# A change to a kernel

A Trainium2 kernel in raw Bass. Each change is traced through the code before it is run; then its result is given, and at the end why.

## The inputs

From the reference program:

~~~python
kernel_name = 'mk_decoder_preln_d1_seqx_r4_e64f81'
~~~

The reference program's inputs, by name, type and shape:

~~~text
x: float32 [8, 256, 512]
ctx_2048: float32 [8, 256, 512]
L0_attn_Wq: float32 [512, 512]
L0_attn_Wk: float32 [512, 128]
L0_attn_Wv: float32 [512, 128]
L0_attn_Wo: float32 [512, 512]
L0_xattn_ssm_kernel: float32 [32, 512]
L0_xattn_D: float32 [32]
L0_ffn_w_gate: float32 [2048, 512]
L0_ffn_w_up: float32 [2048, 512]
L0_ffn_w_down: float32 [512, 2048]
L0_ffn_subln_weight: float32 [2048]
~~~

## The kernel

This version passes the check below. Parts that the changes do not touch are left out, as marked.

~~~python
from contextlib import ExitStack
import concourse.bass as bass
from concourse import mybir
ALU = mybir.AluOpType
ACT = mybir.ActivationFunctionType
AX = mybir.AxisListType
BF16 = mybir.dt.bfloat16
F32 = mybir.dt.float32
F32R = mybir.dt.float32r
I32 = mybir.dt.int32
P = 128
B, T, C = 8, 256, 512
TT = T // P
CK = C // P
HKV, G, DH = 4, 4, 32
HQ = HKV * G
NV = TT * HKV
H2, HD = 32, 8
L = C
LB = L // P
# ... lines 21 to 25 left out
KROW = 640
FF = 2048
# ... lines 28 to 33 stand in the diff
class Signal:
    def __init__(self, sem, per):
        self.sem, self.per = sem, per
    def at(self, turn, n):
        return turn * self.per + n
def wait(eng, signal, turn, n):
    eng.wait_ge(signal.sem, signal.at(turn, n))
# ... lines 41 to 46 left out
def attention(nc, ctx, m, x, xt, ctxt, wq, wv, wo, ssm, dskip, wall, krows):
    def sb(name, shape, dt=F32):
        return ctx.enter_context(nc.sbuf_tensor(name, shape, dt))
    def sig(name, per=1):
        return Signal(ctx.enter_context(nc.semaphore(name)), per)
    NH = HKV + HQ
    wq_s, wv_s, wo_s = sb("wq_s", [P, CK, C]), sb("wv_s", [P, CK, P]), sb("wo_s", [P, CK, C])
    stats, mv = sb("stats", [P, TT, 6]), sb("mv", [P, TT, 2])
# ... lines 55 to 73 left out
    half = sb("half", [P, TT])
    wsum, wrec = sb("wsum", [P, 3]), sb("wrec", [P, 3])
    kp, dk = sb("kp", [H2, KROW]), sb("dk", [H2, 1])
    wst = m.wst
    SB, MB, OB, TB = m.ps[:, 0:2, :], m.ps[:, 2:4, :], m.ps[:, 4:6, :], m.ps[:, 6:8, :]
# ... lines 79 to 87 left out
    c_ident, c_half, c_ones, c_pad, c_kp = (sig(n) for n in ("c_ident", "c_half", "c_ones", "c_pad", "c_kp"))
# ... lines 89 to 98 left out
    d_ws = [sig("d_ws0"), sig("d_ws1")]
    s_abs = sig("s_abs", 2)
# ... lines 101 to 158 left out
    def _(pe):
        def column_sums(bank, w, done):
            for k in range(CK):
                mm = pe.matmul(bank, m.ones[:], w[:, k, :], start=(k == 0), stop=(k == CK - 1))
            mm.then_inc(done.sem, 1)
        def v(i, t, rows=xt_s):
# ... lines 165 to 173 left out
        def q(i, t, k, rows=xt_s):
# ... lines 175 to 178 left out
        def q_transpose(i, after=True):
# ... lines 180 to 204 left out
        def q2_transpose(i, t, has_next=True):
# ... lines 206 to 212 left out
            for k in range(CK):
                mm = pe.transpose(TB[:, t, k * P:(k + 1) * P], xn2[:, t, k * P:(k + 1) * P], m.ident[:])
            mm.then_inc(s_q2t.sem, 1)
        def sum_weights(i, gp, has_prev):
# ... lines 217 to 219 left out
            for kv in range(HKV):
                mm = pe.matmul(weight_bank[gp][kv * DH:(kv + 1) * DH, :], m.ones[:, 0:DH], pts[:, (gp * HKV + kv) % 6, :],
                               start=True, stop=True)
            mm.then_inc(s_den.sem, 1)
        def sum_values(i, gp, s, has_prev):
# ... lines 225 to 230 left out
            for kv in range(HKV):
                mm = pe.matmul(value_bank[gp][kv * DH:(kv + 1) * DH, :], vo[:, s, kv * DH:(kv + 1) * DH],
# ... lines 233 to 235 left out
        def project(i, k):
            wait(pe, s_y, i, max(k, 1))
            for t in range(TT):
                mm = pe.matmul(OB[:, t, :], yt[:, k, t * P:(t + 1) * P], wo_s[:, k, :],
# ... lines 240 to 242 left out
        def turn(i, has_prev=True, has_next=True):
# ... lines 244 to 294 left out
        q_transpose(0, after=False)
# ... lines 296 to 298 left out
        turn(0, has_prev=False)
# ... lines 300 to 306 left out
        convolutions(pe, m, 0).then_inc(m.s_conv.sem, 1)
# ... lines 308 to 311 left out
    def _(act):
# ... lines 313 to 320 left out
        def v_copy(i, first=False):
            if not first:
                wait(act, s_vo, i - 1, 1)
            act.copy(vn.rearrange("p t n -> p (t n)"), v).then_inc(s_vn.sem, 1)
# ... lines 325 to 337 stand in the diff
                         ).then_inc(s_kx.sem, 1)
        def exponential(i, n):
# ... lines 340 to 344 left out
            act.activation(pt[:, s, kv, gp * C:(gp + 1) * C], SB[:, n % 2, :],
                           ACT.Exp, scale=kscale[:, c:c + 1]).then_inc(s_e.sem, 1)
        def q2_out(i, t):
            wait(act, s_q2t, i, t + 1)
            act.copy(m.qo.rearrange("p l b n -> p l (b n)")[:, :, bass.ds(i * T + t * P, P)],
                     TB[:, t, :].rearrange("p (k t) -> p k t", k=CK)).then_inc(s_q2e.sem, 1)
        def project(i, has_prev):
            for t in range(TT):
                wait(act, s_wo, i, t + 1)
                if t == 0 and has_prev:
                    wait(act, s_sso, i - 1, 2)
                elif t == 1:
# ... lines 357 to 367 stand in the diff
            if has_next:
                if has_prev:
# ... lines 370 to 383 left out
            if has_next:
                q_square(i + 1, 1)
            for n in range(11, 16):
# ... lines 387 to 398 stand in the diff
        v_copy(0, first=True)
        for t in range(TT):
            q_square(0, t)
        qk_out(0)
        turn(0, has_prev=False)
# ... lines 404 to 410 left out
    def _(dve):
        def row(i, t):
            return m.x[:, bass.ds(t * B + i, 1), :].rearrange("p o c -> p (o c)")
        def layer_norm_stats(i, stats, mv, ve, bn, agg, var):
            apart(dve)
            for t in range(TT):
                nc.vector.bn_stats(stats[:, t, :], row(i, t)).then_inc(bn.sem, 1)
            for t in range(TT):
                wait(dve, bn, i, t + 1)
                apart(dve)
                nc.vector.bn_aggr(mv[:, t, :], stats[:, t, :]).then_inc(agg.sem, 1)
            wait(dve, agg, i, 2)
            nc.vector.tensor_scalar(ve[:], mv[:, :, 1], LN_EPS, None, ALU.add).then_inc(var.sem, 1)
        def rows_var(i, first=False):
            if not first:
                wait(dve, s_rs1, i - 1, 1)
            layer_norm_stats(i, stats, mv, ve1, s_bn1, s_mv1, s_ve1)
            nc.vector.tensor_scalar(ev1[:], mv[:, :, 1], LN_EPS, RMS_EPS, ALU.add, ALU.mult).then_inc(s_ev1.sem, 1)
# ... lines 429 to 438 left out
        def qk_sums(i, t, after=False):
# ... lines 440 to 469 left out
        def k_scales(i, first=False):
# ... lines 471 to 506 left out
        def weight_sums():
            dve.wait_ge(s_abs.sem, WCH)
            nc.vector.tensor_reduce(wsum[:], m.wabs.rearrange("p (w k) -> p w k", w=3), AX.X, ALU.add
                                    ).then_inc(c_sum.sem, 1)
# ... lines 511 to 518 left out
        def turn(i, has_prev=True, has_next=True, more=True, older=True):
# ... lines 520 to 555 left out
        rows_var(0, first=True)
# ... lines 557 to 561 left out
        k_scales(0, first=True)
# ... lines 563 to 571 left out
        turn(0, has_prev=False, older=False)
        turn(1, older=False)
# ... lines 574 to 580 left out
    def _(pool):
        def power(out, var, signal_in, signal_out, i):
            wait(pool, signal_in, i, 1)
            nc.gpsimd.tensor_tensor(out[:], var[:], half[:], ALU.pow).then_inc(signal_out.sem, 1)
        def values(i, first=False):
# ... lines 586 to 600 left out
        def turn(i, has_prev=True, has_next=True):
            if has_prev:
                power(ro, ve3, s_ve3, s_ro, i - 1)
            add_weights(i, 0, has_prev)
            if has_prev:
                power(rs4, ve4, s_ve4, s_rs4, i - 1)
            for n in range(1, 2 * HKV):
                add_weights(i, n, has_prev)
            if has_next:
                power(rs1, ve1, s_ve1, s_rs1, i + 1)
                values(i + 1)
# ... lines 612 to 617 left out
        values(0, first=True)
        turn(0, has_prev=False)
# ... lines 620 to 629 left out
def load_toeplitz(eng, m, krows, h, r):
    eng.dma_start(m.toep[r][:], bass.AP(krows.tensor, h * KROW, [[1, P], [1, L]])).then_inc(m.d_toep[r].sem, 16)
# ... lines 632 to 636 left out
def context_products(nc, m, r, first):
    c, kv = m.ctx[r][:], m.kv[r].rearrange("p l (b s) -> p (l b) s", s=PAIRS)
    n = HD // 2 - first
    whole = nc.gpsimd.tensor_tensor(window(kv, first, (PAIRS, LB * B), (1, n), (HD // 2, HD)),
                                    window(c, 0, (CW, LB * B), (0, n), (1, HD)),
                                    window(c, first, (CW, LB * B), (1, n), (1, HD)), ALU.mult)
# ... lines 643 to 650 stand in the diff
                           m.kv[r][:, lb - d, :].rearrange("p (b s) -> p b s", s=PAIRS),
                           start=(d == 0), stop=(d == lb))
    return mm
def convolve(nc, ctx, m, ctxt, wall, krows):
    def sb(name, shape, dt=F32):
        return ctx.enter_context(nc.sbuf_tensor(name, shape, dt))
    def sig(name, per=1):
        return Signal(ctx.enter_context(nc.semaphore(name)), per)
    NB = LB * B
    wst = m.wst
    wt = m.wt.rearrange("p a (b n) -> p (a b) n", n=C)
    qo = m.qo.rearrange("p l b n -> p (l b) n")
# ... lines 663 to 666 left out
    s_ys, s_qd, s_z1, s_z2, s_red = (sig(n) for n in ("s_ys", "s_qd", "s_z1", "s_z2", "s_red"))
    s_sq = m.s_sq
    s_rnd, s_tern = sig("s_rnd"), sig("s_tern")
    m.s_z1, m.s_red, m.s_tern, m.ys = s_z1, s_red, s_tern, ys
    PR, H = H2 // 2, HD // 2
    def sums(r):
        return m.ps[:, LB * r:LB * (r + 1), :].rearrange("p l (b s) -> p (l b) s", s=WIDE)
    def multiply(dve, h, r):
        dve.wait_ge(s_ys.sem, h + 1)
        dve.wait_ge(s_qd.sem, h + 1)
        y, q = sums(r), qd[r][:]
        nc.vector.tensor_tensor(z[r][:, :, :, 0:H],
                                y[:, :, 0:H * HD].rearrange("p n (j d) -> p n j d", d=H),
                                window(q, 0, (2 * HD, NB), (1, HD), (1, H)), ALU.mult)
        nc.vector.tensor_tensor(z[r][:, :, :, H].rearrange("p n (a j) -> p n a j", j=H),
                                y[:, :, H * HD:PAIRS][:, :, None, :].broadcast_to([P, NB, 2, H]),
                                window(q, H, (2 * HD, NB), (H, 2), (1, H)), ALU.mult).then_inc(s_z1.sem, 1)
    def add_up(dve, h, r):
        dve.wait_ge(s_z1.sem, h + 1)
        dve.wait_ge(s_z2.sem, h + 1)
        apart(dve)
        nc.vector.tensor_reduce(qo[:, :, bass.ds(h * HD, HD)], z[r][:], AX.X, ALU.add).then_inc(s_red.sem, 1)
    def sync(sp):
        def toeplitz(i, r):
            sp.wait_ge(m.s_conv.sem, 2 * i + r - 1)
            load_toeplitz(sp, m, krows, 2 * i + r, r)
        def context(i, r):
            sp.wait_ge(m.s_kv.sem, 2 * i + r - 1)
            sp.wait_ge(s_sq.sem, 2 * i + r - 1)
            load_context(sp, m, ctxt, 2 * i + r, r)
        def weights(i, s, first=False):
            if not first:
# ... lines 699 to 707 stand in the diff
            weights(i, 0)
# ... lines 709 to 718 stand in the diff
            pool.wait_ge(s_qd.sem, h + 1)
            if not first:
                pool.wait_ge(s_red.sem, h - 1)
            nc.gpsimd.tensor_tensor(z[r][:, :, :, HD - SHIFTS:HD].rearrange("p n j s -> p n s j"),
                                    window(ys[r][:], SHIFTS - 1, (SHIFTS * EW, NB), (EW - 1, SHIFTS), (1, HD)),
                                    window(qd[r][:], HD - 1, (2 * HD, NB), (-1, SHIFTS), (1, HD)), ALU.mult
                                    ).then_inc(s_z2.sem, 1)
        def turn(i, r, first=False):
            h = 2 * i + r
            pool.wait_ge(m.s_conv.sem, h - 1)
            pool.wait_ge(m.d_ctx[r].sem, 16 * (i + 1))
            context_products(nc, m, r, 1).then_inc(m.s_kv.sem, 1)
# ... lines 731 to 752 stand in the diff
            if not first:
                act.wait_ge(s_z2.sem, h - 1)
            y = sums(r)[:, :, 0:H * HD].rearrange("p n (i d) -> p n d i", d=H)[:, :, 1:H, :]
            act.copy(ys[r][:, :, :, SHIFTS:SHIFTS + HD], y)
            act.copy(ys[r][:, :, :, 0:SHIFTS], y[:, :, :, HD - SHIFTS:HD]).then_inc(s_ys.sem, 1)
# ... lines 758 to 761 left out
        def double(h, r, first=False):
            if not first:
                act.wait_ge(s_z1.sem, h - 1)
# ... lines 765 to 767 left out
        def ternary(i, s):
            n = 3 * i + s
            act.wait_ge(d_wc[s].sem, (i + 1) * 16)
            apart(act)
            act.activation(wst[:, s, :], wst[:, s, :], ACT.Identity, bias=m.magic[:, 0:1],
                           scale=m.wscale[:, bass.ds(n, 1)]).then_inc(s_rnd.sem, 1)
            act.wait_ge(s_rnd.sem, n + 1)
            apart(act)
            act.activation(wt[:, bass.ds(n, 1), :].rearrange("p o n -> p (o n)"),
                           wst[:, s, :], ACT.Sign, bias=m.magic[:, 1:2]).then_inc(s_tern.sem, 1)
        def turn(i, first=False):
            for r in range(2):
                empty(2 * i + r, r, first)
                squares(2 * i + r + 2, r, i + 2)
                ternary(i, 2 * r)
                double(2 * i + r + 2, r)
                if r == 0:
                    ternary(i, 1)
        for r in range(2):
            double(r, r, first=True)
# ... lines 788 to 802 stand in the diff
                add_up(dve, 2 * i + r - 1, 1 - r)
    return sync, tensor, scalar, vector, gpsimd, multiply, add_up
def ffn(nc, ctx, m, g, out, multiply, add_up):
    def sb(name, shape, dt=F32):
        return ctx.enter_context(nc.sbuf_tensor(name, shape, dt))
    def two(name, shape, dt=F32):
        return [sb(f"{name}{r}", shape, dt) for r in range(2)]
    def sig(name, per=1):
        return Signal(ctx.enter_context(nc.semaphore("f_" + name)), per)
    IC = FF // C
    FK = FF // P
    gate_w, up_w = m.wt[:, 0:4, :], m.wt[:, 4:8, :]
    down_w = m.wt[:, 8:12, :].rearrange("p a (b n) -> p (a b) n", n=C)
# ... lines 816 to 822 stand in the diff
    st, mv, ve, rs = sb("st", [P, 6]), sb("mv3", [P, 2]), sb("ve", [P, 1]), sb("rs", [P, 1])
    xq32, xq = sb("xq32", [P, C])[:], two("xq", [P, C], BF16)
    mx, cl, rc, s127, cx, cx2 = (sb(n, [P, 1]) for n in ("mx", "cl", "rc", "s127", "cx", "cx2"))
    cf_all = sb("cf_all", [P, NT])
    xqt = two("xqt", [P, CK, P], BF16)
# ... lines 828 to 830 left out
    act_w = [m.big[:, 0:FF], m.big[:, FF:2 * FF]]
# ... lines 832 to 834 left out
    mb4 = sb("mb4", [P, IC])
    cc, sm, var, r4, cr, mb, bm, rb, qs = (sb(n, [P, 1]) for n in (
        "cc", "sm", "var", "r4", "cr", "mb", "bm", "rb", "qs"))
    fd = two("fd", [P, 1])
# ... lines 839 to 851 stand in the diff
    s_a32, s_a8, s_dn, s_fin = (sig(n) for n in ("a32", "a8", "dn", "fin"))
    d_a8t, d_xqt = ([sig(f"d_{n}{r}") for r in range(2)] for n in ("a8t", "xqt"))
    d_place = sig("d_place", 16)
    s_half, s_turned14, s_out14, s_scaled15, s_int_act, s_int_pool, s_turned15, s_even15, s_odd15 = (
        sig(n) for n in ("half14", "turned14", "out14", "scaled15", "int_act", "int_pool", "turned15", "even15",
                         "odd15"))
# ... lines 858 to 864 stand in the diff
        turn(4, 0, pair=2)
        turn(5, 1, pair=2, stores=1)
        with fori(3, NT // 2 - 1) as i:
            for r in range(2):
                turn(2 * i + r, r, pair=i, stores=i - 2 + r)
        turn(NT - 2, 0, pair=NT // 2 - 1, stores=NT // 2 - 3, rows=False)
        turn(NT - 1, 1, pair=NT // 2 - 1, stores=NT // 2 - 2, rows=False, more=False)
    turned_a, turned_b = m.ps[:, 4, :].bitcast(BF16), m.ps[:, 6, :].bitcast(BF16)
    turned_14 = [turned_a, turned_b]
# ... lines 874 to 880 stand in the diff
            wait(sp, s_turned, t - 1, 1)
            place(t, half)
        def store(t, r, half=0):
            wait(sp, s_fin, t, 1)
            sp.dma_start(outv[bass.ds(t * TT - half * (NT - 1), 1)].rearrange("o p c -> (o p) c"), ot[r][:]
# ... lines 886 to 890 left out
        def turn_rows(t, r, first=False):
            if not first:
                wait(sp, s_u, t - 2, IC)
                apart(sp)
# ... lines 895 to 906 stand in the diff
        turn_act(0, 0)
        turn_rows(3, 1)
# ... lines 909 to 913 left out
        sp.wait_ge(m.s_red.sem, H2)
# ... lines 915 to 928 left out
        for t in range(11, NT - 1):
# ... lines 930 to 932 left out
            turn_rows(t + 1, (t + 1) % 2)
            store(t - 3, (t + 1) % 2, 1)
        turn_act(NT - 3, 1)
        for t in range(NT - 4, NT):
# ... lines 937 to 943 stand in the diff
                wait(pe, s_x2, t - 1, 1)
# ... lines 945 to 955 stand in the diff
                pe.wait_ge(m.s_tern.sem, PIECES)
            else:
                wait(pe, s_fin, t - 1, 1)
            for k in range(FK):
# ... lines 960 to 969 stand in the diff
                elif after:
                    wait(pe, s_a, t - 1, n + 3)
                for bank, wt, s in ((GB, gate_w, s_g), (UB, up_w, s_u)):
                    for k in range(CK):
# ... lines 974 to 991 stand in the diff
                mm = pe.transpose(turned_14[h][:, k * P:(k + 1) * P], act8[0][:, h * HF + k * P:h * HF + (k + 1) * P],
                                  identb[:])
            mm.then_inc(s_turned14.sem, 1)
        def last_turned(n):
            pe.wait_ge(s_int_act.sem if n % 2 == 0 else s_int_pool.sem, n // 2 + 1)
            for k in range(CK):
                mm = pe.transpose(turned_15[n][:, k * P:(k + 1) * P], act8[1][:, n * C + k * P:n * C + (k + 1) * P],
                                  identb[:])
            mm.then_inc(s_turned15.sem, 1)
        def last_down(bank, acts, n, done, count):
            pe.wait_ge(done.sem, count)
            for k in range(n * CK, (n + 1) * CK):
                mm = pe.matmul(bank, acts[:, k, :], down_w[:, k, :], start=(k == 0), stop=(k == FK - 1))
# ... lines 1005 to 1012 left out
        last_turned(3)
# ... lines 1014 to 1020 stand in the diff
            wait(act, s_rl, t, n + 1)
            act.activation(r2[n % 2][:], rl[n % 2][:], ACT.Square).then_inc(s_r2.sem, 1)
        def square(t, n, after=True):
            wait(act, s_a, t, n + 1)
            if n >= 1:
                wait(act, s_as, t, n)
            elif after:
# ... lines 1028 to 1036 stand in the diff
            act.activation(xq32, xn, ACT.Identity, bias=m.magic[:, 0:1], scale=s127[:]).then_inc(s_x32.sem, 1)
        def quantise(t, r):
            wait(act, s_qs, t, 1)
# ... lines 1040 to 1058 stand in the diff
            act.wait_ge(s_turned14.sem, h + 1)
            act.copy(act8t[0][:, h * FK // 2:(h + 1) * FK // 2, :].rearrange("p k t -> p (k t)"), turned_14[h]
# ... lines 1061 to 1069 left out
    def vector(dve):
        def row(t):
            return m.x[:, bass.ds(t, 1), :].rearrange("p o c -> p (o c)")
        def rows_x2(t, bank=TB):
            wait(dve, s_turned, t, 1)
            nc.vector.tensor_tensor(row(t), bank, row(t), ALU.add).then_inc(s_x2.sem, 1)
        def rows_stats(t):
            wait(dve, s_x2, t, 1)
            apart(dve)
            nc.vector.bn_stats(st[:], row(t)).then_inc(s_bn.sem, 1)
        def rows_mean(t):
            wait(dve, s_bn, t, 1)
            apart(dve)
            nc.vector.bn_aggr(mv[:], st[:]).then_inc(s_mv.sem, 1)
# ... lines 1084 to 1097 stand in the diff
            wait(dve, s_cl, t, 1)
            nc.vector.reciprocal(rc[:], cl[:]).then_inc(s_rc.sem, 1)
            nc.vector.tensor_scalar(cx[:], cl[:], 1.0 / 127.0, None, ALU.mult).then_inc(s_cx.sem, 1)
            wait(dve, s_rc, t, 1)
            nc.vector.tensor_scalar(s127[:], rc[:], 127.0, None, ALU.mult).then_inc(s_s127.sem, 1)
            wait(dve, s_cx, t, 1)
# ... lines 1104 to 1114 stand in the diff
            if n >= 2 or after:
                tp, np_ = (t, n - 1) if n >= 2 else (t - 1, n - 1 + IC)
                wait(dve, s_as, tp, np_)
                wait(dve, s_w, tp, np_)
            nc.vector.tensor_tensor(a[n % 2][:], UB[:, n % 2, :], r2[n % 2][:], ALU.mult).then_inc(s_a.sem, 1)
        def greatest(t, n, r):
            wait(dve, s_w, t, n + 1)
            nc.vector.tensor_reduce(mb4[:, n:n + 1], act_w[r][:, n * C:(n + 1) * C], AX.X, ALU.max,
                                    apply_absolute_value=True).then_inc(s_mb4.sem, 1)
        def scale(t, r):
            cf = cf_all[:, bass.ds(t, 1)]
            wait(dve, s_as, t, IC)
            nc.vector.tensor_reduce(sm[:], ss[:], AX.X, ALU.add).then_inc(s_sm.sem, 1)
            nc.vector.tensor_scalar(cc[:], cf, cf, 1.0 / FF, ALU.mult, ALU.mult).then_inc(s_cc.sem, 1)
            wait(dve, s_cc, t, 1)
            wait(dve, s_sm, t, 1)
            nc.vector.tensor_scalar(var[:], sm[:], cc[:], SUB_EPS, ALU.mult, ALU.add).then_inc(s_var.sem, 1)
            wait(dve, s_mb4, t, IC)
            nc.vector.tensor_reduce(mb[:], mb4[:], AX.X, ALU.max).then_inc(s_mb.sem, 1)
        def scale_b(t, r):
            cf = cf_all[:, bass.ds(t, 1)]
            wait(dve, s_r4, t, 1)
            nc.vector.tensor_scalar(cr[:], r4[:], cf, None, ALU.mult).then_inc(s_cr.sem, 1)
            wait(dve, s_mb, t, 1)
            wait(dve, s_cr, t, 1)
            nc.vector.tensor_scalar(bm[:], mb[:], cr[:], Q_EPS, ALU.mult, ALU.max).then_inc(s_bm.sem, 1)
# ... lines 1141 to 1143 left out
            nc.vector.tensor_scalar(qs[:], rb[:], cr[:], 127.0, ALU.mult, ALU.mult).then_inc(s_qs.sem, 1)
            nc.vector.tensor_scalar(fd[r][:], bm[:], m.wmean[:, 2:3], 1.0 / 127.0, ALU.mult, ALU.mult
                                    ).then_inc(s_fd.sem, 1)
        def final(t, r, stores, bank=DB):
            wait(dve, s_dn, t, 1)
            wait(dve, s_fd, t, 1)
            if some(stores):
# ... lines 1151 to 1185 stand in the diff
            greatest(t, 2, r)
        nc.vector.memset(half[:], -0.5).then_inc(c_half.sem, 1)
# ... lines 1188 to 1213 stand in the diff
        final(NT - 3, 1, NT // 2 - 2)
        scale_b(NT - 1, 1)
        dve.wait_ge(s_half.sem, 2)
        dve.wait_ge(s_qs.sem, NT)
        for n in range(IC):
            nc.vector.tensor_scalar(act32[:, n * C:(n + 1) * C], act_w[1][:, n * C:(n + 1) * C], qs[:], MAGIC,
                                    ALU.mult, ALU.add).then_inc(s_scaled15.sem, 1)
        for n in (0, 2):
            dve.wait_ge(s_turned15.sem, n + 1)
            nc.vector.tensor_copy(act8t[1][:, n * CK:(n + 1) * CK, :].rearrange("p k t -> p (k t)"), turned_15[n]
# ... lines 1224 to 1236 stand in the diff
            if after:
                wait(pool, s_dn, t - 2, 1)
            apart(pool)
            nc.gpsimd.tensor_scalar(act8[r][:], act32, 1.0, -MAGIC, ALU.mult, ALU.add).then_inc(s_a8.sem, 1)
        def rows_integers(t, r, stored):
            wait(pool, s_x32, t, 1)
            if some(stored):
                pool.wait_ge(d_xqt[r].sem, stored * 16)
# ... lines 1245 to 1270 stand in the diff
                                    ).then_inc(done.sem, 1)
        wait(pool, s_a32, NT - 2, 1)
# ... lines 1273 to 1282 left out
def decoder_layer(nc, x, xt, ctxt, wq, wv, wo, ssm, dskip, wall, g, out):
    krows = nc.dram_tensor("krows", (H2, KROW), F32, kind="Internal").ap()
    with ExitStack() as ctx:
        def sb(name, shape, dt=F32):
            return ctx.enter_context(nc.sbuf_tensor(name, shape, dt))
        m = Memory()
        m.x = sb("x_all", [P, NT, C])
        m.qo = sb("qo", [P, LB, B, T])
        m.big = sb("big", [P, 8192])[:]
        m.ident, m.ones = sb("ident", [P, P]), sb("ones", [P, P])
        m.magic = sb("magic", [P, 2])
        m.wabs, m.wscale, m.wmean = sb("wabs", [P, WCH]), sb("wscale", [P, PIECES]), sb("wmean", [P, 3])
        m.ps = ctx.enter_context(nc.psum_tensor("ps", [P, 8, 512], F32))
# ... lines 1296 to 1300 left out
        m.s_kv, m.s_sq, m.s_conv = (Signal(ctx.enter_context(nc.semaphore(n)), 1) for n in ("s_kv", "s_csq", "s_conv"))
        with ExitStack() as stage:
            m.wst = stage.enter_context(nc.sbuf_tensor("wst", [P, 2, FF], F32))
            attention(nc, stage, m, x, xt, ctxt, wq, wv, wo, ssm, dskip, wall, krows)
        m.wt = sb("wt", [P, WCH, FF], BF16)
        m.wst = sb("wst2", [P, 4, C])
        conv_sync, conv_tensor, conv_scalar, conv_vector, conv_gpsimd, multiply, add_up = convolve(
            nc, ctx, m, ctxt, wall, krows)
        ffn_sync, ffn_tensor, ffn_scalar, ffn_vector, ffn_gpsimd = ffn(nc, ctx, m, g, out, multiply, add_up)
# ... lines 1310 to 1333 stand in the diff
    from concourse.bass_utils import run_bass_kernel_spmd
    f = {k: np.ascontiguousarray(v) for k, v in inputs.items()}
# ... lines 1336 to 1356 left out
~~~

## The check

Each version is built for the chip and then run in the instruction-level simulator with its race detector on. The run must end, and the outputs must be finite and agree with the reference within bounds. A version can fail by a data race, a semaphore race, a deadlock, NaN or inf, wrong values, a read of memory that it has not written, or a refusal by the build. The simulator fills memory that was never written with NaN and refuses most reads of bytes that still belong to an earlier tile. The race detector takes semaphore waits and drains, with what follows from them, as order. Queue order serves between TensorE's matmuls and transposes, except in the row-tile case below; on another engine it does not order a compute instruction's write after an earlier compute instruction's read, whatever the distance. It also counts as data races, when nothing orders them, two engines on one PSUM bank and 32-partition quadrant, reads included; two matmuls from different row tiles of one tiling mode into one bank and quadrant; and two Pool instructions in which different Q7 cores both read or both write the same 16 partitions, the cores being counted from each operand's start partition. A wait on an engine's compute instruction covers its earlier compute instructions. Most reads of SBUF or PSUM bytes last written under another tensor's name are refused, padding included.

## Change 1, to the kernel above

~~~diff
--- before.py
+++ after.py
@@ -28,6 +28,7 @@
 NT = B * TT
 WCH = 12
 PIECES = WCH * FF // C
+EARLY = 9
 LN_EPS, RMS_EPS, SUB_EPS, Q_EPS = 1e-5, 1.1920929e-07, 1e-6, 1e-5
 RSQRT_GUESS = float(0x5F3759DF)
 MAGIC = 12582912.0
@@ -325,13 +326,15 @@
         def q_square(i, t):
             wait(act, s_q, i, t + 1)
             act.activation(sq[:, t, P:P + C], MB[:, t, :], ACT.Square).then_inc(s_sq.sem, 1)
-        def qk_out(i):
+        def qk_out(i, sums=False):
             def q_high(t):
                 wait(act, s_qt, i, t + 1)
                 act.copy(qpart[0].rearrange("p (g t) -> p g t", g=G)[:, :, t * P:(t + 1) * P].bitcast(F32R),
                          TB[:, t, :].rearrange("p (k t) -> p k t", k=CK)).then_inc(s_qhi.sem, 1)
             q_high(0)
             q_high(1)
+            if sums:
+                weight_sums(i - 1, 1)
             for h in range(2):
                 wait(act, s_kt, i, h + 1)
                 act.copy(kx[:, 2 * h:2 * h + 2, :].rearrange("p k t -> p (k t)").bitcast(F32R), MB[:, h, :]
@@ -357,11 +360,10 @@
                     wait(act, s_sso, i, 1)
                 act.activation(osq, OB[:, t, :], ACT.Square, accum_out=sso[:, t:t + 1]
                                ).then_inc(s_sso.sem, 1)
-        def weight_sums(i):
-            for r in range(2):
-                act.wait_ge(d_ws[r].sem, i * 16)
-                act.activation(wst[:, r, :], wst[:, r, :], ACT.Abs,
-                               accum_out=m.wabs[:, bass.ds((i - 1) * 2 + r, 1)]).then_inc(s_abs.sem, 1)
+        def weight_sums(i, r):
+            act.wait_ge(d_ws[r].sem, i * 16)
+            act.activation(wst[:, r, :], wst[:, r, :], ACT.Abs,
+                           accum_out=m.wabs[:, bass.ds((i - 1) * 2 + r, 1)]).then_inc(s_abs.sem, 1)
         def turn(i, has_prev=True, has_next=True):
             for n in range(3):
                 exponential(i, n)
@@ -387,12 +389,12 @@
                 exponential(i, n)
             if has_prev:
                 q2_out(i - 1, 0)
+            if has_next and has_prev:
+                weight_sums(i, 0)
             if has_next:
-                qk_out(i + 1)
+                qk_out(i + 1, sums=has_prev)
             if has_prev:
                 q2_out(i - 1, 1)
-            if has_next and has_prev:
-                weight_sums(i)
             project(i, has_prev)
         k_square(0)
         k_high(0)
@@ -643,8 +645,8 @@
     if first == 0:
         whole.then_inc(m.s_sq.sem, 1)
     return nc.gpsimd.tensor_tensor(kv[:, :, HD * HD // 2:PAIRS], c[:, :, 0:HD // 2], c[:, :, HD // 2:HD], ALU.mult)
-def convolutions(pe, m, r):
-    for lb in range(LB):
+def convolutions(pe, m, r, blocks=range(LB)):
+    for lb in blocks:
         for d in range(lb + 1):
             mm = pe.matmul(m.ps[:, LB * r + lb, :].rearrange("p (b s) -> p b s", s=WIDE)[:, :, 0:PAIRS],
                            m.toep[r][:, d * P:(d + 1) * P],
@@ -699,9 +701,7 @@
                 sp.wait_ge(s_tern.sem, 3 * i + s - 2)
             sp.dma_start(wst[:, s, :], wall[bass.ds(3 * i + s, 1)].rearrange("o p n -> (o p) n")
                          ).then_inc(d_wc[s].sem, 16)
-        for s in range(3):
-            weights(0, s, first=True)
-        with sp.Fori(1, PR - 1) as i:
+        def turn(i):
             toeplitz(i, 0)
             context(i + 1, 0)
             toeplitz(i, 1)
@@ -709,10 +709,11 @@
             weights(i, 1)
             context(i + 1, 1)
             weights(i, 2)
-        for r in range(2):
-            toeplitz(PR - 1, r)
         for s in range(3):
-            weights(PR - 1, s)
+            weights(0, s, first=True)
+        with sp.Fori(1, EARLY) as i:
+            turn(i)
+        return turn, toeplitz, weights
     def gpsimd(pool):
         def multiply_shifted(h, r, first=False):
             pool.wait_ge(s_ys.sem, h + 1)
@@ -731,22 +732,25 @@
             multiply_shifted(h - 2, r, first)
         for r in range(2):
             turn(1, r, first=True)
-        with pool.Fori(2, PR) as i:
+        with pool.Fori(2, EARLY) as i:
             for r in range(2):
                 turn(i, r)
-        for r in range(2):
-            multiply_shifted(H2 - 2 + r, r)
+        return turn, multiply_shifted
     def tensor(pe):
-        def conv(h, r, heads_loaded):
+        def ready(h, r, heads_loaded):
             pe.wait_ge(m.d_toep[r].sem, heads_loaded * 16)
             pe.wait_ge(m.s_kv.sem, h + 1)
             pe.wait_ge(s_sq.sem, h + 1)
+        def conv(i, r):
+            pe.wait_ge(s_z1.sem, 2 * i + r - 1)
+            ready(2 * i + r, r, i + 1)
             convolutions(pe, m, r).then_inc(m.s_conv.sem, 1)
-        conv(1, 1, 1)
-        with pe.Fori(1, PR) as i:
+        ready(1, 1, 1)
+        convolutions(pe, m, 1).then_inc(m.s_conv.sem, 1)
+        with pe.Fori(1, EARLY) as i:
             for r in range(2):
-                pe.wait_ge(s_z1.sem, 2 * i + r - 1)
-                conv(2 * i + r, r, i + 1)
+                conv(i, r)
+        return ready, conv
     def scalar(act):
         def empty(h, r, first=False):
             act.wait_ge(m.s_conv.sem, h + 1)
@@ -788,15 +792,16 @@
         turn(0, first=True)
         with act.Fori(1, PR - 1) as i:
             turn(i)
-        for r in range(2):
-            empty(H2 - 2 + r, r)
-        for s in range(3):
-            ternary(PR - 1, s)
+        empty(H2 - 2, 0)
+        ternary(PR - 1, 0)
+        ternary(PR - 1, 1)
+        empty(H2 - 1, 1)
+        return ternary
     def vector(dve):
         multiply(dve, 0, 0)
         multiply(dve, 1, 1)
         add_up(dve, 0, 0)
-        with dve.Fori(1, PR - 1) as i:
+        with dve.Fori(1, EARLY) as i:
             for r in range(2):
                 dve.wait_ge(s_red.sem, 2 * i + r - 1)
                 multiply(dve, 2 * i + r, r)
@@ -816,7 +821,6 @@
     qo = m.qo.rearrange("p l b n -> p l (b n)")
     toep, kv0, kv1 = m.toep, m.kv[0].rearrange("p l n -> p (l n)"), m.kv[1].rearrange("p l n -> p (l n)")
     ys = [y.rearrange("p n d e -> p (n d e)") for y in m.ys]
-    gb = m.wst.rearrange("p a n -> p (a n)")
     identb = sb("identb", [P, P], BF16)
     half, w3 = sb("fhalf", [P, 1]), sb("w3", [P, 1])
     conv_part = sb("conv_part", [P, LB, P])
@@ -839,13 +843,14 @@
     ot = two("ot", [P, C])
     GB, UB, TB, DB = m.ps[:, 0:2, :], m.ps[:, 2:4, :], m.ps[:, 4, :], m.ps[:, 7, :]
     xn = m.ps[:, 5, :]
-    tbb = TB.bitcast(BF16)
-    first_banks, first_rows = [GB[:, 0, :], GB[:, 1, :]], UB[:, 0, :].bitcast(BF16)
-    d_g, c_ident, c_half, c_w3 = (sig(n) for n in ("g_in", "ident", "half", "w3"))
+    HEAD_TURNED = (20, 25)
+    first_banks = [m.ps[:, 1, :], m.ps[:, LB + 1, :]]
+    d_g = [sig(f"g_in{n}") for n in range(IC)]
+    c_half, c_w3, c_ident = sig("half"), sig("w3"), sig("ident")
     s_turned, s_x2, s_bn, s_mv, s_ve, s_rs, s_xn = (sig(n) for n in (
         "turned", "x2", "bn", "mv", "ve", "rs", "xn"))
     s_mx, s_cl, s_rc, s_s127, s_cx, s_cx2, s_cf = (sig(n) for n in ("mx", "cl", "rc", "s127", "cx", "cx2", "cf"))
-    s_x32, s_xq, s_xqt, s_xqe = (sig(n) for n in ("x32", "xq", "xqt", "xqe"))
+    s_x32, s_xq = sig("x32"), sig("xq")
     s_g, s_u, s_rl, s_r2, s_a, s_as, s_w, s_mb4 = (sig(n, IC) for n in ("g", "u", "rl", "r2", "a", "as", "w", "mb4"))
     s_sm, s_cc, s_var, s_r4, s_mb, s_cr, s_bm, s_rb, s_qs, s_fd = (sig(n) for n in (
         "sm", "cc", "var", "r4", "mb", "cr", "bm", "rb", "qs", "fd"))
@@ -858,7 +863,7 @@
     d_o = [sig("d_o0"), sig("d_o1")]
     outv = out.rearrange("b (t p) c -> (b t) p c", p=P)
     def schedule(turn, fori):
-        turn(0, 0, after=False, last=False)
+        turn(0, 0, after=False, last=False, more=False)
         turn(1, 1, last=False)
         turn(2, 0, pair=1, final_first=False)
         turn(3, 1, pair=1)
@@ -874,7 +879,12 @@
     turned_15 = [m.ps[:, b, :].bitcast(BF16)[:, 0:C] for b in (5, 3, 2, 1)]
     last_bank = m.ps[:, 0, :]
     HF = FF // 2
-    def sync(sp):
+    def gain_at(n):
+        return m.wst[:, (n + IC - 1) % IC, :]
+    def sync(sp, conv_turn, toeplitz, weights):
+        def gain(n):
+            sp.dma_start(gain_at(n), g[n * C:(n + 1) * C].rearrange("(o n) -> o n", o=1).broadcast_to([P, C])
+                         ).then_inc(d_g[n].sem, 16)
         def place(t, half=0):
             sp.dma_start(conv_part[:], qo[:, :, bass.ds(t * T - half * (B * T - P), P)]).then_inc(d_place.sem, 16)
         def place_next(t, half=0):
@@ -895,12 +905,22 @@
             wait(sp, s_xq, t, 1)
             apart(sp)
             sp.dma_start(xqt[r][:], xq[r][:], transpose=True).then_inc(d_xqt[r].sem, 16)
+        gain(0)
+        for i in range(EARLY, H2 // 2 - 1):
+            conv_turn(i)
+            if i == 12:
+                turn_rows(0, 0, first=True)
+        toeplitz(H2 // 2 - 1, 0)
+        turn_rows(1, 1, first=True)
+        toeplitz(H2 // 2 - 1, 1)
+        for s in range(3):
+            weights(H2 // 2 - 1, s)
         sp.wait_ge(m.s_red.sem, H2 // 2)
         place(2)
-        sp.wait_ge(m.s_tern.sem, PIECES)
-        sp.dma_start(gb[:], g.rearrange("(o n) -> o n", o=1).broadcast_to([P, FF])).then_inc(d_g.sem, 16)
+        for n in range(1, IC):
+            sp.wait_ge(m.s_tern.sem, PIECES - IC + 1 + n)
+            gain(n)
         place_next(3)
-        turn_rows(1, 1, first=True)
         place_next(4)
         turn_rows(2, 0)
         place_next(5)
@@ -937,7 +957,7 @@
             store(t, t % 2, 1)
         for r in range(2):
             sp.wait_ge(d_o[r].sem, 16 * NT // 2)
-    def tensor(pe):
+    def tensor(pe, ready, conv):
         def turn_conv_part(t, part=conv_part, bank=TB):
             if part is conv_part:
                 wait(pe, d_place, t - 2, 16)
@@ -945,11 +965,6 @@
             for k in range(LB):
                 mm = pe.transpose(bank[:, k * P:(k + 1) * P], part[:, k, :], m.ident[:])
             mm.then_inc(s_turned.sem, 1)
-        def turn_first_rows():
-            wait(pe, s_xq, 0, 1)
-            for k in range(CK):
-                mm = pe.transpose(first_rows[:, k * P:(k + 1) * P], xq[0][:, k * P:(k + 1) * P], identb[:])
-            mm.then_inc(s_xqt.sem, 1)
         def down(t, r, turned, first=False):
             pe.wait_ge(d_a8t[r].sem, turned * 16)
             if first:
@@ -960,10 +975,7 @@
                 mm = pe.matmul(DB, act8t[r][:, k, :], down_w[:, k, :], start=(k == 0), stop=(k == FK - 1))
             mm.then_inc(s_dn.sem, 1)
         def turn(t, r, after=True, last=True, rows=True, more=True, pair=0, stores=0, final_first=True):
-            if after:
-                pe.wait_ge(d_xqt[r].sem, (pair + r) * 16)
-            else:
-                wait(pe, s_xqe, t, 1)
+            pe.wait_ge(d_xqt[r].sem, (pair + 1) * 16)
             for n in range(IC):
                 if n >= 2:
                     wait(pe, s_a, t, n - 1)
@@ -974,18 +986,28 @@
                         mm = pe.matmul(bank[:, n % 2, :], xqt[r][:, k, :], wt[:, k, n * C:(n + 1) * C],
                                        start=(k == 0), stop=(k == CK - 1))
                     mm.then_inc(s.sem, 1)
-                if n == 0 and rows:
+                if n == (0 if after else 1) and rows:
+                    if not after:
+                        pe.wait_ge(m.s_z1.sem, H2)
                     turn_conv_part(t + 2)
             if last:
                 down(t - 2, r, pair, first=not final_first)
-        pe.wait_ge(m.s_red.sem, H2 // 2)
+        for h in range(2 * EARLY, H2):
+            if h not in HEAD_TURNED:
+                conv(h // 2, h % 2)
+                continue
+            t = HEAD_TURNED.index(h)
+            pe.wait_ge(m.s_z1.sem, h - 1)
+            pe.wait_ge(m.s_red.sem, H2 // 2)
+            turn_conv_part(t, qo[:, :, t * T:t * T + P], first_banks[t])
+            ready(h, h % 2, h // 2 + 1)
+            convolutions(pe, m, h % 2, (3, 2, 0))
+            wait(pe, s_x2, t, 1)
+            convolutions(pe, m, h % 2, (1,)).then_inc(m.s_conv.sem, 1)
         pe.wait_ge(m.s_z1.sem, H2 - 1)
-        for t in range(2):
-            turn_conv_part(t, qo[:, :, t * T:t * T + P], first_banks[t])
-        pe.wait_ge(c_ident.sem, 2)
-        turn_first_rows()
         pe.wait_ge(m.s_tern.sem, PIECES * 2 // 3)
         schedule(turn, pe.Fori)
+        pe.wait_ge(c_ident.sem, 2)
         for h in range(2):
             pe.wait_ge(s_half.sem, h + 1)
             for k in range(FK // 2):
@@ -1014,7 +1036,7 @@
         for n in range(IC):
             mm = last_down(last_bank, act8t[1], n, s_even15 if n % 2 == 0 else s_odd15, n // 2 + 1)
         mm.then_inc(s_dn.sem, 1)
-    def scalar(act):
+    def scalar(act, ternary):
         def relu(t, n):
             wait(act, s_g, t, n + 1)
             act.activation(rl[n % 2][:], GB[:, n % 2, :], ACT.Relu).then_inc(s_rl.sem, 1)
@@ -1028,9 +1050,6 @@
                 wait(act, s_as, t - 1, IC)
                 wait(act, s_sm, t - 1, 1)
             act.activation(asq[:], a[n % 2][:], ACT.Square, accum_out=ss[:, n:n + 1]).then_inc(s_as.sem, 1)
-        def first_rows_out():
-            wait(act, s_xqt, 0, 1)
-            act.copy(xqt[0].rearrange("p k t -> p (k t)"), first_rows[:, 0:C]).then_inc(s_xqe.sem, 1)
         def rows_scaled(t):
             wait(act, s_s127, t, 1)
             wait(act, s_xq, t - 1, 1)
@@ -1040,19 +1059,24 @@
             act.activation(act32, act_w[r], ACT.Identity, bias=m.magic[:, 0:1], scale=qs[:]).then_inc(s_a32.sem, 1)
         def turn(t, r, after=True, last=True, rows=True, more=True, pair=0, stores=0, final_first=True):
             relu(t, 0)
+            if after and not last:
+                rows_scaled(t + 1)
             if after:
                 square(t - 1, 3)
             relu(t, 1)
-            if more:
+            if more and last:
                 rows_scaled(t + 1)
+            if not after:
+                square(t, 0, after)
+                ternary(H2 // 2 - 1, 2)
             relu(t, 2)
-            square(t, 0, after)
+            if after:
+                square(t, 0)
             square(t, 1)
             relu(t, 3)
             if after:
                 quantise(t - 1, 1 - r)
             square(t, 2)
-        first_rows_out()
         schedule(turn, act.Fori)
         square(NT - 1, 3)
         for h in range(2):
@@ -1084,14 +1108,16 @@
         def rows_var(t):
             wait(dve, s_mv, t, 1)
             nc.vector.tensor_scalar(ve[:], mv[:, 1:2], LN_EPS, None, ALU.add).then_inc(s_ve.sem, 1)
-        def rows_norm(t, first=False):
+        def rows_norm(t, to=xn):
             wait(dve, s_rs, t, 1)
-            if not first:
+            if to is xn:
                 wait(dve, s_x32, t - 1, 1)
-            nc.vector.tensor_scalar(xn, row(t), mv[:, 0:1], rs[:], ALU.subtract, ALU.mult).then_inc(s_xn.sem, 1)
-        def rows_greatest(t):
+            elif t == 1:
+                wait(dve, s_xq, t - 1, 1)
+            nc.vector.tensor_scalar(to, row(t), mv[:, 0:1], rs[:], ALU.subtract, ALU.mult).then_inc(s_xn.sem, 1)
+        def rows_greatest(t, of=xn):
             wait(dve, s_xn, t, 1)
-            nc.vector.tensor_reduce(mx[:], xn, AX.X, ALU.max, apply_absolute_value=True).then_inc(s_mx.sem, 1)
+            nc.vector.tensor_reduce(mx[:], of, AX.X, ALU.max, apply_absolute_value=True).then_inc(s_mx.sem, 1)
         def rows_scale(t):
             wait(dve, s_mx, t, 1)
             nc.vector.tensor_scalar(cl[:], mx[:], Q_EPS, None, ALU.max).then_inc(s_cl.sem, 1)
@@ -1104,11 +1130,39 @@
             nc.vector.tensor_scalar(cx2[:], cx[:], cx[:], w3[:], ALU.mult, ALU.mult).then_inc(s_cx2.sem, 1)
             wait(dve, s_cx2, t, 1)
             nc.vector.tensor_scalar(cf_all[:, bass.ds(t, 1)], cx2[:], cx[:], None, ALU.mult).then_inc(s_cf.sem, 1)
-        def first_rows_int():
-            wait(dve, s_s127, 0, 1)
-            nc.vector.tensor_scalar(xq32, xn, s127[:], MAGIC, ALU.mult, ALU.add).then_inc(s_x32.sem, 1)
-            wait(dve, s_x32, 0, 1)
-            nc.vector.tensor_scalar(xq[0][:], xq32, -MAGIC, None, ALU.add).then_inc(s_xq.sem, 1)
+        def first_rows_int(t):
+            wait(dve, s_s127, t, 1)
+            wait(dve, s_mx, t, 1)
+            nc.vector.tensor_scalar(xq32, xq32, s127[:], MAGIC, ALU.mult, ALU.add).then_inc(s_x32.sem, 1)
+            wait(dve, s_x32, t, 1)
+            nc.vector.tensor_scalar(xq[t][:], xq32, -MAGIC, None, ALU.add).then_inc(s_xq.sem, 1)
+        def first_rows(t, step):
+            if step == 0:
+                rows_x2(t, first_banks[t])
+            elif step == 1:
+                rows_stats(t)
+                rows_mean(t)
+                rows_var(t)
+            elif step == 2:
+                rows_norm(t, xq32)
+                rows_greatest(t, xq32)
+            elif step == 3:
+                rows_scale(t)
+            elif step == 4:
+                first_rows_int(t)
+        def first_turn():
+            chunk(0, 0, False)
+            chunk(0, 1, False)
+            rows_x2(2)
+            rows_stats(2)
+            rows_mean(2)
+            rows_var(2)
+            greatest(0, 0, 0)
+            chunk(0, 2)
+            rows_norm(2)
+            chunk(0, 3)
+            rows_greatest(2)
+            rows_scale(2)
         def chunk(t, n, after=True):
             wait(dve, s_r2, t, n + 1)
             wait(dve, s_u, t, n + 1)
@@ -1151,35 +1205,37 @@
                 dve.wait_ge(d_o[r].sem, stores * 16)
             nc.vector.scalar_tensor_tensor(ot[r][:], bank, fd[r][:], row(t), ALU.mult, ALU.add).then_inc(s_fin.sem, 1)
         def turn(t, r, after=True, last=True, rows=True, more=True, pair=0, stores=0, final_first=True):
-            chunk(t, 0, after)
+            if not after:
+                first_turn()
+                return
+            chunk(t, 0)
+            if not last:
+                greatest(t - 1, 1, 1 - r)
+                greatest(t - 1, 2, 1 - r)
             if last and final_first:
                 final(t - 3, 1 - r, stores)
-            if not after:
-                rows_norm(t + 1)
-                rows_greatest(t + 1)
-                rows_scale(t + 1)
             if rows:
                 rows_x2(t + 2)
-            if after:
-                greatest(t - 1, 3, 1 - r)
+            greatest(t - 1, 3, 1 - r)
             if rows:
                 rows_stats(t + 2)
-            chunk(t, 1, after)
-            if after:
-                scale(t - 1, 1 - r)
+            chunk(t, 1)
+            if not last:
+                add_up(dve, H2 - 2, 0)
+            scale(t - 1, 1 - r)
             if rows:
                 rows_mean(t + 2)
                 rows_var(t + 2)
-            if after:
-                wait(dve, s_mb, t - 1, 1)
+            wait(dve, s_mb, t - 1, 1)
             greatest(t, 0, r)
-            if after:
-                scale_b(t - 1, 1 - r)
+            scale_b(t - 1, 1 - r)
             chunk(t, 2)
             greatest(t, 1, r)
             if rows:
                 rows_norm(t + 2)
             chunk(t, 3)
+            if last and not final_first:
+                add_up(dve, H2 - 1, 1)
             if rows:
                 rows_greatest(t + 2)
                 rows_scale(t + 2)
@@ -1188,26 +1244,14 @@
         nc.vector.tensor_scalar(w3[:], m.wmean[:, 0:1], m.wmean[:, 0:1], m.wmean[:, 1:2], ALU.mult, ALU.mult
                                 ).then_inc(c_w3.sem, 1)
         dve.wait_ge(c_w3.sem, 1)
-        odd, even = H2 - 1, H2 - 2
-        dve.wait_ge(m.s_red.sem, even - 1)
-        multiply(dve, even, 0)
-        add_up(dve, even - 1, 1)
-        rows_x2(0, first_banks[0])
-        rows_stats(0)
-        dve.wait_ge(m.s_red.sem, odd - 1)
-        multiply(dve, odd, 1)
-        rows_mean(0)
-        rows_var(0)
-        add_up(dve, even, 0)
-        rows_norm(0, first=True)
-        rows_greatest(0)
-        rows_scale(0)
-        first_rows_int()
-        rows_x2(1, first_banks[1])
-        rows_stats(1)
-        add_up(dve, odd, 1)
-        rows_mean(1)
-        rows_var(1)
+        for h in range(2 * EARLY, H2 - 1):
+            for t in range(2):
+                first_rows(t, h + 1 - HEAD_TURNED[t])
+            dve.wait_ge(m.s_red.sem, h - 1)
+            multiply(dve, h, h % 2)
+            add_up(dve, h - 1, 1 - h % 2)
+        dve.wait_ge(m.s_red.sem, H2 - 2)
+        multiply(dve, H2 - 1, 1)
         schedule(turn, dve.Fori)
         greatest(NT - 1, 3, 1)
         scale(NT - 1, 1)
@@ -1224,13 +1268,13 @@
                                   ).then_inc(s_even15.sem, 1)
         final(NT - 2, 0, NT // 2 - 1)
         final(NT - 1, 1, NT // 2 - 1, last_bank)
-    def gpsimd(pool):
+    def gpsimd(pool, conv_turn, multiply_shifted):
         def power(out, var, ready, done, t):
             wait(pool, ready, t, 1)
             nc.gpsimd.tensor_tensor(out[:], var[:], half[:], ALU.pow).then_inc(done.sem, 1)
         def weigh(t, n, r):
             wait(pool, s_a, t, n + 1)
-            nc.gpsimd.tensor_tensor(act_w[r][:, n * C:(n + 1) * C], a[n % 2][:], gb[:, n * C:(n + 1) * C], ALU.mult
+            nc.gpsimd.tensor_tensor(act_w[r][:, n * C:(n + 1) * C], a[n % 2][:], gain_at(n), ALU.mult
                                     ).then_inc(s_w.sem, 1)
         def integers(t, r, after=True):
             wait(pool, s_a32, t, 1)
@@ -1245,26 +1289,37 @@
             apart(pool)
             nc.gpsimd.tensor_scalar(xq[r][:], xq32, 1.0, -MAGIC, ALU.mult, ALU.add).then_inc(s_xq.sem, 1)
         def turn(t, r, after=True, last=True, rows=True, more=True, pair=0, stores=0, final_first=True):
+            if not after:
+                for n in range(IC):
+                    pool.wait_ge(d_g[n].sem, 16)
+                    weigh(t, n, r)
+                    if n == 0:
+                        power(rs, ve, s_ve, s_rs, t + 2)
+                return
+            if not last:
+                rows_integers(t + 1, 1 - r, pair + r)
             weigh(t, 0, r)
             weigh(t, 1, r)
-            if after:
-                power(r4, var, s_var, s_r4, t - 1)
-            if more:
-                rows_integers(t + 1, 1 - r, pair)
+            power(r4, var, s_var, s_r4, t - 1)
+            if more and last:
+                rows_integers(t + 1, 1 - r, pair + r)
             if rows:
                 power(rs, ve, s_ve, s_rs, t + 2)
             weigh(t, 2, r)
             weigh(t, 3, r)
             if after and more:
                 integers(t - 1, 1 - r, after=last and final_first)
+        pool.wait_ge(c_half.sem, 1)
+        for h in range(2 * EARLY, H2):
+            conv_turn(h // 2, h % 2)
+            if h - 2 in HEAD_TURNED:
+                power(rs, ve, s_ve, s_rs, HEAD_TURNED.index(h - 2))
         nc.gpsimd.memset(identb[:], 0.0).then_inc(c_ident.sem, 1)
         pool.wait_ge(c_ident.sem, 1)
         nc.gpsimd.affine_select(out=identb[:], in_=identb[:], compare_op=ALU.not_equal, fill=1.0, base=0,
                                 pattern=[[-1, P]], channel_multiplier=1).then_inc(c_ident.sem, 1)
-        pool.wait_ge(c_half.sem, 1)
-        power(rs, ve, s_ve, s_rs, 0)
-        power(rs, ve, s_ve, s_rs, 1)
-        pool.wait_ge(d_g.sem, 16)
+        for r in range(2):
+            multiply_shifted(H2 - 2 + r, r)
         schedule(turn, pool.Fori)
         def integers_of(r, a, b, done):
             nc.gpsimd.tensor_scalar(act8[r][:, a:b], act32[:, a:b], 1.0, -MAGIC, ALU.mult, ALU.add
@@ -1310,24 +1365,20 @@
         block = ctx.enter_context(nc.Block())
         @block.sync
         def _(sp):
-            conv_sync(sp)
-            ffn_sync(sp)
+            ffn_sync(sp, *conv_sync(sp))
         @block.tensor
         def _(pe):
-            conv_tensor(pe)
-            ffn_tensor(pe)
+            ffn_tensor(pe, *conv_tensor(pe))
         @block.scalar
         def _(act):
-            conv_scalar(act)
-            ffn_scalar(act)
+            ffn_scalar(act, conv_scalar(act))
         @block.vector
         def _(dve):
             conv_vector(dve)
             ffn_vector(dve)
         @block.gpsimd
         def _(pool):
-            conv_gpsimd(pool)
-            ffn_gpsimd(pool)
+            ffn_gpsimd(pool, *conv_gpsimd(pool))
 def kernel(**inputs):
     import numpy as np
     import concourse.bacc as bacc
~~~

### Trace

1. Hunks in order.
- `EARLY = 9` is a new constant.
- Attention ACT: `weight_sums(i)` is split into `weight_sums(i, r)`. r=0 goes before `qk_out`, r=1 inside it. Touches `wst`, `m.wabs`, `s_abs`, `d_ws`.
- `convolutions` gains `blocks`.
- Conv `sync`, `gpsimd`, `tensor` and `vector` loops end at `EARLY`; the remaining heads are handed to `ffn`. Touches `s_z2`, `s_red`, `s_conv`, `s_z1`.
- Conv `scalar` keeps its loop to `PR - 1` and hands over `ternary(15, 2)`.
- `ffn` names: `gb` becomes `gain_at` over slots of `m.wst`; `first_banks` become banks 1 and 5; `HEAD_TURNED = (20, 25)`; `d_g` becomes a list; `s_xqt` and `s_xqe` are removed.
- `ffn` sync: heads 18 to 31, `gain(n)`, `turn_rows(0)` and `turn_rows(1)` by DMA.
- `ffn` tensor: heads 18 to 31 with two early transposes; the wait becomes `d_xqt[r] >= (pair + 1) * 16`.
- `ffn` scalar: `rows_scaled` and `ternary` are reordered.
- `ffn` vector: `first_rows` steps among heads 18 to 30; `first_turn`; `add_up` 30 and 31 deferred into turns 1 and 2.
- `ffn` gpsimd: a `c_half` wait, then heads 18 to 31 with two `power` calls, then `identb`, then `multiply_shifted` 30 and 31.
- Block: the returned functions are passed on.

2. Attention. `qk_out(i + 1, sums=has_prev)` calls `weight_sums(i - 1, 1)` with its own argument i+1, so it gets turn i, the same turn as `weight_sums(i, 0)`. `s_abs` still rises by two per turn, and the columns `(i - 1) * 2 + r` are the same. Each piece keeps its own `d_ws[r]` wait. This closes.

3. Trip counts of the conv stage. NB = 32, H2 = 32, PR = 16. The old vector loop `Fori(1, PR - 1)` was followed by `multiply(dve, even, 0)` with even = 30, so it ended at i = 14, head 29: the end is exclusive. The new `Fori(1, EARLY)` therefore runs i = 1..8, heads 2..17.

4. Vector by hand. Before the loop: multiply 0, multiply 1, add_up 0. The body is `multiply(dve, 2 * i + r, r)` then `add_up(dve, 2 * i + r - 1, 1 - r)`.
- i=1: multiply 2, add_up 1, multiply 3, add_up 2.
- i=4: multiply 8, add_up 7, multiply 9, add_up 8.
- i=8: multiply 16, add_up 15, multiply 17, add_up 16.

So `conv_vector` ends with `add_up(dve, 16, 0)`, which does `dve.wait_ge(s_z2.sem, h + 1)`, that is `s_z2 >= 17`.

5. Pool by hand. `s_z2` rises by one only in `multiply_shifted(h, r)`. `turn(i, r)` sets `h = 2 * i + r` and calls `multiply_shifted(h - 2, r, first)`.
- `turn(1, r)`: heads 0 and 1, `s_z2` = 2.
- i=2: heads 2 and 3, giving 4.
- i=5: heads 8 and 9, giving 10.
- i=8 (last, since the loop is `Fori(2, EARLY)`): heads 14 and 15, giving 16.

`conv_gpsimd` then returns with `s_z2` = 16. The 17th increment, from `multiply_shifted(16, 0)`, belongs to `conv_turn(9, 0)` in `ffn`'s gpsimd.

6. What does Pool meet before `conv_turn(9, 0)`? `ffn_gpsimd(pool, *conv_gpsimd(pool))` emits `pool.wait_ge(c_half.sem, 1)` first, and only then `for h in range(2 * EARLY, H2): conv_turn(h // 2, h % 2)`. `c_half` is `ffn`'s `sig("half")`. Its printed increment is `nc.vector.memset(half[:], -0.5).then_inc(c_half.sem, 1)`, in `ffn`'s `vector`, at the head of that body after the function definitions.

7. Where does Vector reach that memset? The block runs `conv_vector(dve)` and then `ffn_vector(dve)` on one Vector stream. The memset lies behind `add_up(dve, 16, 0)` and its wait `s_z2 >= 17`. The Trainium skill's architecture page gives each engine its own instruction stream and program counter, with synchronisation only by semaphores; a wait that is not met holds what follows it in that stream.
- Vector waits for `s_z2` = 17 before setting `c_half`.
- Pool waits for `c_half` = 1 before bringing `s_z2` to 17.

That is a cycle of two. Could another increment of `s_z2` break it? `s_z2` is made in `convolve` and only `multiply_shifted` increments it in the printed code; a second increment per head would also upset the counts `h + 1` and `h - 1` of the passing version. Could `c_half` be the attention signal of the same name? That one is a local of `attention`; `ffn` creates its own with prefix `f_`.

8. Did the passing order contain the same cycle? There the vector loop ended with add_up 28, needing `s_z2 >= 29`, while the pool loop to i = 15 plus its tail reached head 31 before `c_half` was waited for. So the cycle comes from cutting both loops at 9 with Pool two heads behind, and putting the `c_half` wait in front of the continuation.

9. Remaining places, briefly: PSUM. At h = 20 PE waits `s_z1 >= 19`, so multiply 18 and the ACT copy behind `s_ys` have left banks 0 to 3. Transposes go to bank 1, blocks 3, 2 and 0 avoid it, and block 1 waits for `s_x2`. At h = 25 bank 5 is treated alike. No conflict.

10. Would the early rows deadlock by themselves? Vector at h = 21 needs `s_rs` 1 from Pool after `conv_turn(11, 0)`. That needs `s_conv >= 21`, `s_ys >= 21` and `s_red >= 19`; add_up 18 is issued at Vector's h = 19. This closes. Row tile 1 at h = 26 needs Pool's h = 27 with `s_red >= 24`, given at h = 24. This closes too.

11. Gains and DMA counts. Slot 3 of `m.wst` is unused by weights 0 to 2. Gains 1 to 3 wait for `s_tern` 46, 47 and 48, each the last read of slots 0, 1 and 2. `ternary(15, 2)` runs in ACT's turn 0, needing only early chunks. `d_xqt` now counts tiles 0 and 1, so `(pair + 1) * 16` and `stored = pair + r` agree: turn 1 waits for 16 on `d_xqt[0]`, turn 3 for 32.

12. Buffers that `ffn` aliases onto `ys` and `m.big` stand in left-out lines, so their overlap with the deferred heads 30 and 31 cannot be judged; execution would not get that far.

13. Weighing. The cycle of steps 4 to 7 holds on every schedule and comes at head 16, before any of the new row work. Forecast: the run stops with Vector in `add_up(16)` on `s_z2 >= 17` and Pool on `c_half >= 1`, the other engines stalling behind them: a deadlock.

Verdict before the run: it deadlocks (chance of passing: 3 in 100).

### Result

The version deadlocked.

~~~text
DeadlockException: Deadlock detected!
simulate(): machine quiescent with 5 timeline(s) still parked — deadlock:
  Core 0: PL waits for DVE, DVE waits for ACT, ACT waits for PL.
  The program has branches, so an instruction said to be still to come may never run.
  Core 0: PL is stuck at I-5008 (EventSemaphore, just before kernel.py:642): f_half (Sem194) is 0 and must be >= 1. DVE I-3947 (Memset, kernel.py:1243) would add 1, but comes 8 instructions after I-3932, where DVE is stuck.
  Core 0: DVE is stuck at I-3932 (EventSemaphore, just before kernel.py:680): s_ys (Sem183) is 17 and must be >= 18. ACT I-3380 (TensorCopy, kernel.py:761) adds 1 on each pass of its loop, and ACT is stuck in that loop at I-5457; 3 more instructions would add to it.
  Core 0: ACT is stuck at I-5457 (FusedRegOps, just before kernel.py:770): s_z2 (Sem186) is 16 and must be >= 17. PL I-5014 (TensorTensor, kernel.py:723) would add 1, but comes 4 instructions after I-5008, where PL is stuck; 15 more instructions would add to it.
  Core 0: SP is stuck at I-2037 (EventSemaphore, just before kernel.py:635): s_kv (Sem104) is 18 and must be >= 19. PL I-5010 (TensorTensor, kernel.py:647) would add 1, but comes 2 instructions after I-5008, where PL is stuck; 13 more instructions would add to it.
  Core 0: PE is stuck at I-2425 (EventSemaphore, just before kernel.py:651): s_kv (Sem104) is 18 and must be >= 19. PL I-5010 (TensorTensor, kernel.py:647) would add 1, but comes 2 instructions after I-5008, where PL is stuck; 13 more instructions would add to it.
~~~

## Trying a fix

Steps 5 to 8 found it: PL I-5008 awaits f_half >= 1 ahead of the s_z2 increment. The message adds ACT: s_z2 16 of 17 holds it, and s_ys 17 of 18 holds DVE before memset I-3947. Pool must wait only at its first `power`, after `conv_turn(11, 0)`.

~~~diff
--- before.py
+++ after.py
@@ -1310,8 +1310,8 @@
             if after and more:
                 integers(t - 1, 1 - r, after=last and final_first)
-        pool.wait_ge(c_half.sem, 1)
         for h in range(2 * EARLY, H2):
             conv_turn(h // 2, h % 2)
             if h - 2 in HEAD_TURNED:
+                pool.wait_ge(c_half.sem, 1)
                 power(rs, ve, s_ve, s_rs, HEAD_TURNED.index(h - 2))
         nc.gpsimd.memset(identb[:], 0.0).then_inc(c_ident.sem, 1)
~~~

Pool can now raise `s_z2` to 17, which frees ACT, then Vector and its memset, long before head 22 needs `half`. Both `power` calls stay behind the wait. The early transposes and row steps close by hand at heads 20 to 28. The main risk is a race hidden until now: turn 0 starts before `add_up` 30 and 31, and buffers placed in left-out lines may overlap `ys` or `z`. Chance of passing: 77 in 100.

The patched version passed the check.

The run confirms that moving the wait behind the first continued heads clears the deadlock, in the simulator only, not on a chip. The patch cures the fault and gives nothing up. The second wait, before the other `power`, is redundant. "Pool must wait only at its first `power`" is too strong: right after `conv_turn(9, 0)`, where `s_z2` is 17, would also serve. The feared overlap of left-out buffers was a guess; no race was reported.

## Why change 1 failed

The rule comes from the Trainium skill: engines have their own streams and meet only through semaphores, and unsatisfiable waits hang. Before the change, `conv_gpsimd` finished `multiply_shifted(31, 1)` ahead of the setup wait, so no convolution head on Pool stood behind the wait for Vector's memset. A chip would hang too (not run).

The trace in hindsight. The forecast of a deadlock was right, and steps 5 to 7 decided it. Step 13 is false where it says "Vector in `add_up(16)` on `s_z2 >= 17`": DVE parks earlier, in `multiply` of head 17, on `s_ys >= 18`. Its words "the other engines stalling behind them" are false of ACT, which is a member of the reported ring. The cycle "of two" in step 7 is a true dependency of the printed code, but the reported ring has three engines. ACT's wait in it likely stands in left-out lines of `double`, which the trace did not need. Steps 9 to 11 recount correctly, and the patched version's pass supports them; step 12 rested on left-out lines, and that pass settles its doubt for the simulator.

To carry over. When loops on several engines are cut at a new bound and continued in another function, list the semaphore counts each engine holds at the cut, and check that no setup wait in front of a continuation needs a signal that, directly or through other engines, comes only after a wait for that continuation's increments.
